# A change to a kernel

A Trainium2 kernel in Tile for eight cores. Each change is traced through the code before it is run; then its result is given, and at the end why.

## The inputs

From the reference program:

~~~python
kernel_name = 'mk_seq_postln_d1_jaxref_r4_8d1ddb'
~~~

The reference program's inputs, by name, type and shape, before any split over the cores:

~~~text
L0_attn_x: bfloat16 [4, 1024, 512]
L0_attn_Wq: bfloat16 [512, 1024]
L0_attn_Wk: bfloat16 [512, 256]
L0_attn_Wv: bfloat16 [512, 256]
L0_attn_Wo: bfloat16 [1024, 512]
L0_attn_lambda_q1: bfloat16 [32]
L0_attn_lambda_k1: bfloat16 [32]
L0_attn_lambda_q2: bfloat16 [32]
L0_attn_lambda_k2: bfloat16 [32]
L0_attn_gn_w: bfloat16 [1024]
L0_attn_gn_b: bfloat16 [1024]
L0_ffn_W_up: bfloat16 [2048, 512]
L0_ffn_W_gate: bfloat16 [2048, 512]
L0_ffn_W_down: bfloat16 [512, 2048]
~~~

## The kernel

This version passes the check below. Parts that the changes do not touch are left out, as marked.

~~~python
import math
import ml_dtypes
import numpy as np
import concourse.bass as bass
import concourse.tile as tile
from concourse import mybir
BF = mybir.dt.bfloat16
F32 = mybir.dt.float32
I32 = mybir.dt.int32
ACT = mybir.ActivationFunctionType
ALU = mybir.AluOpType
AX = mybir.AxisListType
ENG = mybir.EngineType
GROUP = [list(range(8))]
T = 1024
# ... lines 16 to 18 left out
def input_shard_spec():
    j = ("core_b", "hbm")
    r = ("core_a", "core_b", "hbm")
    return {
        "L0_attn_Wq": (None, j),
        "L0_attn_Wk": (None, j),
        "L0_attn_Wv": (None, j),
# ... lines 26 to 31 left out
def _tables():
    d = np.arange(128) % 32
    inv = 1.0 / 10000.0 ** ((d // 2) * 2 / 32.0)
    ang = inv[:, None] * np.arange(T)[None, :]
    cossin = np.concatenate([np.cos(ang), np.sin(ang)], axis=1)
    rot = np.zeros((128, 128), np.float32)
    for p in range(0, 128, 2):
        rot[p + 1, p] = -1.0
        rot[p, p + 1] = 1.0
    ident = np.eye(128, dtype=np.float32)
    blk = np.kron(np.eye(2), np.ones((64, 64))).astype(np.float32) / 64.0
    bf = ml_dtypes.bfloat16
    return cossin.astype(bf), np.concatenate([rot, ident], axis=1).astype(bf), blk
def kernel(tc, ins, outs):
    nc = tc.nc
    x = ins["L0_attn_x"]
    out = outs[0]
    cossin_np, rotid_np, blk_np = _tables()
    cs_d = nc.inline_tensor(cossin_np, name="cs_tab")
    ri_d = nc.inline_tensor(rotid_np, name="ri_tab")
    bo_d = nc.inline_tensor(blk_np, name="bo_tab")
    with (
        tc.tile_pool(name="const", bufs=1) as cp,
        tc.tile_pool(name="big", bufs=5) as bp,
# ... lines 56 to 103 stand in the diff
        neghalf = cp.tile([128, 2], F32, name="neghalf")
        nc.gpsimd.memset(neghalf[:], -0.5)
        onesf = cp.tile([128, 128], F32, name="onesf")
        nc.gpsimd.memset(onesf[:], 1.0 / (2048 * 512))
        one1 = cp.tile([128, 1], F32, name="one1")
        nc.gpsimd.memset(one1[:], 1.0)
        vaug = []
        for b in range(2):
            va = cp.tile([128, 8, 65], BF, name=f"va{b}")
            nc.gpsimd.memset(va[:, :, 64:65], 1.0)
            vaug.append(va)
        wk = cp.tile([128, 4, 2, 64], BF, name="wk")
        for c in range(2):
            nc.vector.tensor_copy(out=wk[:, :, c, :], in_=wk1[:])
        pwarm = psS.tile([128, 2, 512], F32, tag="S", name="pwarm")
# ... lines 119 to 137 stand in the diff
                else:
                    pp = psM.tile([128, 512], F32, tag="m", name=f"pp{b}{h}{blk}")
# ... lines 140 to 157 stand in the diff
                nc.tensor.matmul(pr, lhsT=rot, rhs=qs[:], start=True, stop=True)
# ... lines 159 to 204 stand in the diff
            nc.vector.tensor_reduce(out=tot[:], in_=W["allp"][:].rearrange("p r f -> p f r"), axis=AX.X, op=ALU.add)
            pw = psM.tile([128, 512], F32, tag="m", name="pw")
            nc.tensor.matmul(pw[:, 0:3], lhsT=onesf[:], rhs=tot[:], start=True, stop=True)
            sc = cp.tile([128, 3], F32, name="wsc")
            nc.vector.tensor_scalar(out=sc[:], in0=pw[:, 0:3], scalar1=1e-8, scalar2=None, op0=ALU.add)
            th = cp.tile([128, 2, 3], F32, name="wth")
            nc.vector.tensor_scalar(out=th[:, 0, :], in0=sc[:], scalar1=0.5, scalar2=None, op0=ALU.mult)
            nc.vector.tensor_scalar(out=th[:, 1, :], in0=sc[:], scalar1=-0.5, scalar2=None, op0=ALU.mult)
            ssum = cp.tile([128, 1], F32, name="ssum")
            nc.vector.tensor_tensor(out=ssum[:], in0=sc[:, 1:2], in1=sc[:, 2:3], op=ALU.mult)
# ... lines 215 to 222 stand in the diff
            tq = wnat[:, n, :]
            na, nb = (2, 4) if n < 2 else (4, 2)
            ws = W["wsend"][:, n * 1024 : (n + 1) * 1024].rearrange("p (k a c) -> p a k c", k=nb, a=na)
            ni = na // 2
            pt = psM.tile([128, ni, nb, 128], BF, tag="m", name=f"wtp{n}{half}")
            for i in range(ni):
                for k in range(nb):
                    s = ((half * ni + i) * nb + k) * 128
                    nc.tensor.transpose(pt[:, i, k, :], tq[:, s : s + 128], ident)
            nc.vector.tensor_copy(out=ws[:, half * ni : (half + 1) * ni, :, :], in_=pt[:])
        def ternary_send():
            wall = cp.tile([128, 8, 3072], BF, name="wall")
            with tc.collective(replica_groups=GROUP, shared_outs=[wall[:]], sems=1) as cc:
                (s0,) = cc.sems
                inc = cc.remote_dma_broadcast_einops(wall[:], W["wsend"][:], remote_sem=s0, repeat="R p f -> S p R f")
                cc.wait_inc(s0, inc, acquire=[wall[:]])
            W["wall"] = wall
        OTs = [bp.tile([128, 2, T], BF, tag="OT", bufs=2, name=f"OT{b}") for b in range(2)]
# ... lines 241 to 249 stand in the diff
        NS = len(steps)
        Stile, etile, accs = {}, {}, {}
        def scores(u):
            b, i, blk, j0, n = steps[u]
            qr = qk[b]
            S = [psS.tile([128, 2, 512], F32, tag="S", name=f"S{u}_{p}") for p in range(2)]
            for jj in range(n):
                j = j0 + jj
                for rg in range(4):
                    ps = slice(rg * 32, rg * 32 + 32)
                    nc.tensor.matmul(
                        S[rg // 2][:, rg % 2, jj * 128 : (jj + 1) * 128],
                        lhsT=qr[ps, 2, j * 128 : (j + 1) * 128],
                        rhs=qr[ps, blk, i * 128 : (i + 1) * 128],
                        start=True, stop=True, skip_group_check=True,
                    )
            Stile[u] = S
        def exps(u, p):
            b, i, blk, j0, n = steps[u]
            e = wp.tile([128, 2, 512], BF, tag="e", bufs=6, name=f"e{u}_{p}")
            nc.scalar.activation(out=e[:, :, 0 : n * 128], in_=Stile[u][p][:, :, 0 : n * 128], func=ACT.Exp, scale=SCALE)
            if j0 + n == i + 1:
                dg = e[:, :, (n - 1) * 128 : n * 128]
                nc.gpsimd.affine_select(out=dg, in_=dg, pattern=[[0, 2], [1, 128]], compare_op=ALU.is_ge, fill=0.0, base=0, channel_multiplier=-1)
            etile[u, p] = e
        def av(u, p):
            b, i, blk, j0, n = steps[u]
            if j0 == 0 and p == 0:
                accs[b, i, blk] = psM.tile([128, 4, 65], F32, tag="m", name=f"acc{b}{i}{blk}")
            acc = accs[b, i, blk]
            e = etile.pop((u, p))
            for jj in range(n):
                for m in range(2):
                    nc.tensor.matmul(
                        acc[:, 2 * p + m, :],
                        lhsT=e[:, m, jj * 128 : (jj + 1) * 128],
                        rhs=vaug[b][:, j0 + jj, :],
                        start=(j0 == 0 and jj == 0 and p == 0 and m == 0),
                        stop=(j0 + jj == i),
                        skip_group_check=True,
                    )
            if p == 1 and j0 + n == i + 1:
                finish_block(b, i, blk, acc)
        def finish_block(b, i, blk, acc):
            if blk == 0:
                Os[b, i] = wp.tile([128, 2, 128], BF, tag="O", bufs=3, name=f"O{b}{i}")
            O = Os[b, i]
            rl = rls[b][:, 2 * i + blk, :]
            nc.vector.reciprocal(out=rl, in_=acc[:, :, 64])
            nrm = wp.tile([128, 2, 2, 64], F32, tag="nrm", name=f"nrm{b}{i}{blk}")
            nc.vector.tensor_tensor(out=nrm[:].rearrange("p a m f -> p (a m) f"), in0=acc[:, :, 0:64], in1=rl[:, :, None].to_broadcast([128, 4, 64]), op=ALU.mult)
            nc.vector.scalar_tensor_tensor(
                out=O[:, blk, :].rearrange("p (a f) -> p a f", a=2),
                in0=nrm[:, :, 1, :], scalar=nlam[:, 0:1], in1=nrm[:, :, 0, :], op0=ALU.mult, op1=ALU.add,
            )
        def transpose_O(b, i):
            O, OT = Os.pop((b, i)), OTs[b]
            po = psM.tile([128, 2, 128], BF, tag="m", name=f"po{b}{i}")
# ... lines 308 to 316 stand in the diff
            nc.vector.tensor_reduce(out=ext[:, 0:1], in_=flat, axis=AX.X, op=ALU.min)
            nc.vector.tensor_reduce(out=ext[:, 1:2], in_=flat, axis=AX.X, op=ALU.max)
            nc.vector.tensor_scalar(out=ext[:, 0:1], in0=ext[:, 0:1], scalar1=RL_LO, scalar2=None, op0=ALU.is_lt)
            bad = cp.tile([128, 1], F32, name=f"bad{b}")
            nc.vector.scalar_tensor_tensor(out=bad[:], in0=ext[:, 1:2], scalar=RL_HI, in1=ext[:, 0:1], op0=ALU.is_gt, op1=ALU.add)
            pb = psM.tile([1, 1], F32, tag="m", name=f"pb{b}")
            nc.tensor.matmul(pb[:], lhsT=bad[:], rhs=one1[:], start=True, stop=True)
            flag = cp.tile([1, 1], I32, name=f"flag{b}")
            nc.vector.tensor_copy(out=flag[:], in_=pb[:])
            rv = nc.values_load(flag[0:1, 0:1], skip_runtime_bounds_check_because="only compared with zero")
            with tc.If(rv > 0):
                exact_attention(b)
        def exact_attention(b):
            qr, va, OT = qk[b], vaug[b], OTs[b]
            qflat = qr[:].rearrange("p c t -> p (c t)")
            OTflat = OT[:].rearrange("p c t -> p (c t)")
            sx = bp.tile([128, T], F32, tag="big", name=f"xs{b}")
            xe = bp.tile([128, 2, T], BF, tag="big", name=f"xe{b}")
            msk = bp.tile([128, 2 * T], F32, tag="big", name=f"xk{b}")
            mx = wp.tile([128, 1], F32, tag="xm", bufs=1, name=f"xm{b}")
            rl = wp.tile([128, 4], F32, tag="xrl", bufs=1, name=f"xrl{b}")
            nrm = wp.tile([128, 2, 2, 64], F32, tag="xn", bufs=1, name=f"xn{b}")
            O = wp.tile([128, 128], BF, tag="xO", bufs=1, name=f"xO{b}")
            qsel = wp.tile([128, 128], BF, tag="xq", bufs=1, name=f"xq{b}")
            nc.gpsimd.memset(msk[:], 0.0)
            nc.gpsimd.affine_select(out=msk[:], in_=msk[:], pattern=[[-1, 2 * T]], compare_op=ALU.is_ge, fill=-3.0e38, base=T, channel_multiplier=1)
            with tc.For_i(0, 2) as blk:
                with tc.For_i(0, 8) as i:
                    acc = psM.tile([128, 4, 65], F32, tag="m", name=f"xacc{b}")
                    nc.vector.tensor_copy(out=qsel[:], in_=qflat[:, bass.ds(blk * T + i * 128, 128)])
                    for rg in range(4):
                        ps = slice(rg * 32, rg * 32 + 32)
                        for h in range(2):
                            Sx = psM.tile([128, 512], F32, tag="m", name=f"xS{b}{rg}{h}")
                            nc.tensor.matmul(Sx[:], lhsT=qsel[ps, :], rhs=qr[ps, 2, h * 512 : (h + 1) * 512], start=True, stop=True)
                            nc.vector.tensor_tensor(out=sx[:, h * 512 : (h + 1) * 512], in0=Sx[:], in1=msk[:, bass.ds(T - i * 128 + h * 512, 512)], op=ALU.add)
                        nc.vector.tensor_reduce(out=mx[:], in_=sx[:], axis=AX.X, op=ALU.max)
                        nc.vector.tensor_scalar(out=sx[:], in0=sx[:], scalar1=mx[:, 0:1], scalar2=None, op0=ALU.subtract)
                        nc.scalar.activation(out=xe[:, 0, :], in_=sx[:], func=ACT.Exp, scale=SCALE)
                        pt = psM.tile([128, 8, 128], BF, tag="m", name=f"xp{b}{rg}")
                        for j in range(8):
                            nc.tensor.transpose(pt[:, j, :], xe[:, 0, j * 128 : (j + 1) * 128], ident)
                        nc.vector.tensor_copy(out=xe[:, 1, :], in_=pt[:].rearrange("p a b -> p (a b)"))
                        for j in range(8):
                            nc.tensor.matmul(acc[:, rg, :], lhsT=xe[:, 1, j * 128 : (j + 1) * 128], rhs=va[:, j, :], start=(rg == 0 and j == 0), stop=(j == 7), skip_group_check=True)
                    nc.vector.reciprocal(out=rl[:], in_=acc[:, :, 64])
                    nc.vector.tensor_tensor(out=nrm[:].rearrange("p a m f -> p (a m) f"), in0=acc[:, :, 0:64], in1=rl[:, :, None].to_broadcast([128, 4, 64]), op=ALU.mult)
                    nc.vector.scalar_tensor_tensor(
                        out=O[:].rearrange("p (a f) -> p a f", a=2),
                        in0=nrm[:, :, 1, :], scalar=nlam[:, 0:1], in1=nrm[:, :, 0, :], op0=ALU.mult, op1=ALU.add,
                    )
                    po = psM.tile([128, 128], BF, tag="m", name=f"xpo{b}")
                    nc.tensor.transpose(po[:], O[:], ident)
                    nc.vector.tensor_copy(out=OTflat[:, bass.ds(blk * T + i * 128, 128)], in_=po[:])
            for q in range(2):
                for blk in range(2):
                    nc.vector.bn_stats(out=bst[b][:, blk, q, :], in_=OT[:, blk, q * 512 : (q + 1) * 512])
        def group_norm_send(b):
            OT = OTs[b]
            mv = cp.tile([128, 2, 2], F32, name=f"mv{b}")
            for blk in range(2):
                nc.vector.bn_aggr(out=mv[:, blk, :], in_=bst[b][:, blk, :, :].rearrange("p a b -> p (a b)"))
            sq = cp.tile([128, 2, 1], F32, name=f"sq{b}")
            nc.vector.tensor_tensor(out=sq[:], in0=mv[:, :, 0:1], in1=mv[:, :, 0:1], op=ALU.mult)
            nc.vector.tensor_tensor(out=mv[:, :, 1:2], in0=mv[:, :, 1:2], in1=sq[:], op=ALU.add)
            pg = psM.tile([128, 512], F32, tag="m", name=f"pg{b}")
            nc.tensor.matmul(pg[:, 0:4], lhsT=bones[:], rhs=mv[:].rearrange("p a b -> p (a b)"), start=True, stop=True)
            gs = cp.tile([128, 2, 2], F32, name=f"gs{b}")
            nc.vector.tensor_copy(out=gs[:].rearrange("p a b -> p (a b)"), in_=pg[:, 0:4])
            gv = cp.tile([128, 2], F32, name=f"gv{b}")
            nc.vector.tensor_tensor(out=gv[:], in0=gs[:, :, 0], in1=gs[:, :, 0], op=ALU.mult)
            nc.vector.tensor_tensor(out=gv[:], in0=gs[:, :, 1], in1=gv[:], op=ALU.subtract)
            nc.vector.tensor_scalar(out=gv[:], in0=gv[:], scalar1=1e-5, scalar2=None, op0=ALU.add)
            nc.gpsimd.tensor_tensor(out=gv[:], in0=gv[:], in1=neghalf[:], op=ALU.pow)
            ga = cp.tile([128, 2], F32, name=f"ga{b}")
            nc.vector.tensor_tensor(out=ga[:], in0=gv[:], in1=gn08[:, 0, :], op=ALU.mult)
            gc = cp.tile([128, 2], F32, name=f"gc{b}")
            nc.vector.tensor_tensor(out=gc[:], in0=gs[:, :, 0], in1=ga[:], op=ALU.mult)
            nc.vector.tensor_tensor(out=gc[:], in0=gn08[:, 1, :], in1=gc[:], op=ALU.subtract)
            snd = bp.tile([128, 8, 256], BF, tag="snd", bufs=2, name=f"snd{b}")
            for blk in range(2):
                nc.vector.tensor_scalar(
                    out=snd[:, :, blk * 128 : (blk + 1) * 128],
                    in0=OT[:, blk, :].rearrange("p (r t) -> p r t", r=8),
                    scalar1=ga[:, blk : blk + 1], scalar2=gc[:, blk : blk + 1], op0=ALU.mult, op1=ALU.add,
                )
            rcv = cp.tile([128, 8, 256], BF, name=f"rcv{b}")
            col = tc.collective(replica_groups=GROUP, shared_outs=[rcv[:]], sems=1)
            cc = col.__enter__()
            (s0,) = cc.sems
            inc = cc.remote_dma_broadcast_einops(rcv[:], snd[:], remote_sem=s0, rearrange="R p S f -> S p R f")
            rcvs[b] = rcv
            def arrive():
                cc.wait_inc(s0, inc, acquire=[rcv[:]])
                col.__exit__(None, None, None)
            return arrive
        rcvs = {}
        def layernorm(u, o, nm):
            st = wp.tile([128, 6], F32, tag="lnst", name=f"lnst{nm}")
            nc.vector.bn_stats(out=st[:], in_=u)
            mv = wp.tile([128, 2], F32, tag="lnmv", name=f"lnmv{nm}")
            nc.vector.bn_aggr(out=mv[:], in_=st[:])
            rs = wp.tile([128, 1], F32, tag="lnrs", name=f"lnrs{nm}")
            nc.vector.tensor_scalar(out=rs[:], in0=mv[:, 1:2], scalar1=1e-5, scalar2=None, op0=ALU.add)
            nc.gpsimd.tensor_tensor(out=rs[:], in0=rs[:], in1=neghalf[:, 0:1], op=ALU.pow)
            nc.vector.tensor_scalar(out=o, in0=u, scalar1=mv[:, 0:1], scalar2=rs[:, 0:1], op0=ALU.subtract, op1=ALU.mult)
        class Ffn:
            def __init__(self, b):
                self.b = b
                self.x1 = cp.tile([128, 2, 512], BF, name=f"x1{b}")
                self.x1T = cp.tile([128, 4, 256], BF, name=f"x1T{b}")
                self.hid = None
                self.y2 = cp.tile([128, 2, 512], BF, name=f"y2{b}")
                self.oall = {}
            def wo_half(self, g, half):
                b, rcv = self.b, rcvs[self.b]
                if half == 0:
                    self.py = psM.tile([128, 512], F32, tag="m", name=f"py{b}{g}")
                for k in range(4 * half, 4 * half + 4):
                    s, blk = g * 4 + k // 2, k % 2
                    nc.tensor.matmul(self.py[:], lhsT=rcv[:, s, blk * 128 : (blk + 1) * 128], rhs=wo[:, k, :], start=(k == 0), stop=(k == 7))
                if half == 1:
                    u = wp.tile([128, 512], F32, tag="u", name=f"u{b}{g}")
                    nc.vector.tensor_tensor(out=u[:], in0=self.py[:], in1=xres[:, 2 * g + b, :], op=ALU.add)
                    layernorm(u[:], self.x1[:, g, :], f"a{b}{g}")
            def pose(self, g):
                b = self.b
                pt = psM.tile([128, 4, 128], BF, tag="m", name=f"px{b}{g}")
                for k in range(4):
                    nc.tensor.transpose(pt[:, k, :], self.x1[:, g, k * 128 : (k + 1) * 128], ident)
                nc.vector.tensor_copy(out=self.x1T[:, :, g * 128 : (g + 1) * 128], in_=pt[:])
            def expert(self, r, eb, dense):
                b, wall, th_ = self.b, W["wall"], W["th"]
                if self.hid is None:
                    self.hid = bp.tile([128, 16, 256], BF, tag="big", name=f"hid{b}")
                nb = 2 if dense else 1
                N = nb * 256
                if dense:
                    pu = psS.tile([128, 2, 512], F32, tag="S", name=f"pu{b}{r}")
                else:
                    pu = psM.tile([128, 2, 256], F32, tag="m", name=f"pu{b}{r}{eb}")
                for w in range(2):
                    for q in range(nb):
                        for k in range(4):
                            o = w * 1024 + k * 256 + (eb + q) * 128
                            nc.tensor.matmul(
                                pu[:, w, q * 256 : (q + 1) * 256], lhsT=wall[:, r, o : o + 128], rhs=self.x1T[:, k, :],
                                start=(k == 0 and (dense or w == 0) and (q == 0)), stop=(k == 3), skip_group_check=True,
                            )
                th = wp.tile([128, 512], F32, tag="th", name=f"th{b}{r}{eb}")
                nc.scalar.activation(out=th[:, 0:N], in_=pu[:, 0, :], func=ACT.Tanh, scale=th_[:, 0, 0:1])
                ug = wp.tile([128, 512], F32, tag="ug", name=f"ug{b}{r}{eb}")
                nc.vector.scalar_tensor_tensor(out=ug[:, 0:N], in0=th[:, 0:N], scalar=1.0, in1=pu[:, 0, :], op0=ALU.add, op1=ALU.mult)
                nc.vector.tensor_tensor(out=self.hid[:, 2 * r + eb : 2 * r + eb + nb, :].rearrange("p a t -> p (a t)"), in0=ug[:, 0:N], in1=pu[:, 1, :], op=ALU.mult)
            def down(self, g, quarter):
                b, wall = self.b, W["wall"]
                if quarter == 0:
                    self.pd = psM.tile([128, 512], F32, tag="m", name=f"pd{b}{g}")
                for k in range(4 * quarter, 4 * quarter + 4):
                    nc.tensor.matmul(self.pd[:], lhsT=self.hid[:, k, g * 128 : (g + 1) * 128], rhs=wall[:, k // 2, 2048 + (k % 2) * 512 : 2048 + (k % 2) * 512 + 512], start=(k == 0), stop=(k == 15))
                if quarter == 3:
                    z = wp.tile([128, 512], F32, tag="u", name=f"z{b}{g}")
                    nc.vector.scalar_tensor_tensor(out=z[:], in0=self.pd[:], scalar=W["ssum"][:, 0:1], in1=self.x1[:, g, :], op0=ALU.mult, op1=ALU.add)
                    layernorm(z[:], self.y2[:, g, :], f"b{b}{g}")
            def gather_out(self, g):
                oall = bp.tile([128, 8, 512], BF, tag="big", name=f"oall{self.b}{g}")
                col = tc.collective(replica_groups=GROUP, shared_outs=[oall[:]], sems=1)
                cc = col.__enter__()
                (s0,) = cc.sems
                inc = cc.remote_dma_broadcast_einops(oall[:], self.y2[:, g, :], remote_sem=s0, repeat="R p f -> S p R f")
                def store():
                    cc.wait_inc(s0, inc, acquire=[oall[:]])
# ... lines 489 to 576 stand in the diff
            ffn1.expert(r, 0, True)
        for g in range(2):
            for q in range(4):
                ffn1.down(g, q)
            ffn1.gather_out(g)()
~~~

## The check

Each version is built for the chip and then run in the instruction-level simulator with its race detector on. The run must end, and the outputs must be finite and agree with the reference within bounds. A version can fail by a data race, a semaphore race, a deadlock, NaN or inf, wrong values, a read of memory that it has not written, or a refusal by the build. The simulator fills memory that was never written with NaN and refuses most reads of bytes that still belong to an earlier tile. Tile gives a tile its slot at its first write; tiles of one tag take their slots in the order in which the code first writes them, while other ready work may be reordered; a deadlock over slots is found when the kernel is built.

## Change 1, to the kernel above

~~~diff
--- before.py
+++ after.py
@@ -56,48 +56,50 @@
         tc.tile_pool(name="work", bufs=2) as wp,
         tc.tile_pool(name="psS", bufs=3, space=bass.MemoryType.PSUM) as psS,
         tc.tile_pool(name="psM", bufs=2, space=bass.MemoryType.PSUM) as psM,
-        tc.manual_schedule(engines={ENG.PE, ENG.Activation, ENG.Pool}),
+        tc.manual_schedule(engines={ENG.PE, ENG.Activation, ENG.Pool, ENG.DVE}),
     ):
         pid = nc.sync.partition_id()
+        xt = [bp.tile([128, 8, 512], BF, tag="big", name=f"x{b}") for b in range(2)]
+        xsrc = [x[bass.ds((pid // 4) * 2 + b, 1), :, :].rearrange("o (n p) d -> p (o n) d", p=128) for b in range(2)]
+        cs_src = cs_d[:, :].rearrange("p (c t) -> p c t", c=2)
         rotid = cp.tile([128, 256], BF, name="rotid")
-        nc.scalar.dma_start(out=rotid[:], in_=ri_d[:, :])
         rot = rotid[:, 0:128]
         ident = rotid[:, 128:256]
-        xt = [bp.tile([128, 8, 512], BF, tag="big", name="x0"), None]
-        def load_x(b):
-            src = x[bass.ds((pid // 4) * 2 + b, 1), :, :].rearrange("o (n p) d -> p (o n) d", p=128)
-            for h in range(4):
-                nc.sync.dma_start(out=xt[b][:, 2 * h : 2 * h + 2, :], in_=src[:, 2 * h : 2 * h + 2, :])
         wk1 = cp.tile([128, 4, 64], BF, name="wk1")
-        nc.scalar.dma_start(out=wk1[:], in_=ins["L0_attn_Wk"][:, :].rearrange("(k p) f -> p k f", p=128))
         wq = cp.tile([128, 4, 256], BF, name="wq")
-        nc.scalar.dma_start(out=wq[:], in_=ins["L0_attn_Wq"][:, :].rearrange("(k p) f -> p k f", p=128))
-        load_x(0)
+        wv = cp.tile([128, 4, 64], BF, name="wv")
         cs = cp.tile([128, 2, T], BF, name="cs")
-        for h in range(2):
-            nc.sync.dma_start(out=cs[:, :, h * 512 : (h + 1) * 512], in_=cs_d[:, :].rearrange("p (c t) -> p c t", c=2)[:, :, h * 512 : (h + 1) * 512])
-        wv = cp.tile([128, 4, 64], BF, name="wv")
-        nc.sync.dma_start(out=wv[:], in_=ins["L0_attn_Wv"][:, :].rearrange("(k p) f -> p k f", p=128))
         wnat = bp.tile([128, 4, 1024], BF, tag="big", name="wnat")
         wu_n = wnat[:, 0, :].rearrange("p (n d) -> p n d", n=2)
         wg_n = wnat[:, 1, :].rearrange("p (n d) -> p n d", n=2)
         wd_n = wnat[:, 2, :].rearrange("p (n d) -> p n d", n=4)
+        lam4 = cp.tile([128, 4, 32], BF, name="lam4")
+        gnwb = cp.tile([128, 2, 2], BF, name="gnwb")
+        bones = cp.tile([128, 128], F32, name="bones")
+        wo = cp.tile([128, 8, 512], BF, name="wo")
+        xres = cp.tile([128, 4, 512], BF, name="xres")
+        nc.scalar.dma_start(out=rotid[:], in_=ri_d[:, :])
+        nc.scalar.dma_start(out=wk1[:], in_=ins["L0_attn_Wk"][:, :].rearrange("(k p) f -> p k f", p=128))
+        nc.scalar.dma_start(out=wq[:], in_=ins["L0_attn_Wq"][:, :].rearrange("(k p) f -> p k f", p=128))
+        def load_x(b, n0):
+            for n in range(n0, n0 + 4, 2):
+                nc.sync.dma_start(out=xt[b][:, n : n + 2, :], in_=xsrc[b][:, n : n + 2, :])
+        load_x(0, 0)
+        nc.sync.dma_start(out=cs[:, :, 0:512], in_=cs_src[:, :, 0:512])
+        nc.sync.dma_start(out=wv[:], in_=ins["L0_attn_Wv"][:, :].rearrange("(k p) f -> p k f", p=128))
+        load_x(0, 4)
+        nc.sync.dma_start(out=cs[:, :, 512:T], in_=cs_src[:, :, 512:T])
+        for n, k in enumerate(("q1", "k1", "q2", "k2")):
+            nc.sync.dma_start(out=lam4[:, n, :], in_=ins["L0_attn_lambda_" + k][None, :].to_broadcast([128, 32]))
         nc.sync.dma_start(out=wu_n, in_=ins["L0_ffn_W_up"][:, :].rearrange("(n p) d -> p n d", p=128))
         nc.sync.dma_start(out=wg_n, in_=ins["L0_ffn_W_gate"][:, :].rearrange("(n p) d -> p n d", p=128))
         nc.sync.dma_start(out=wd_n, in_=ins["L0_ffn_W_down"][:, :].rearrange("(n p) e -> p n e", p=128))
-        lam4 = cp.tile([128, 4, 32], BF, name="lam4")
-        for n, k in enumerate(("q1", "k1", "q2", "k2")):
-            nc.sync.dma_start(out=lam4[:, n, :], in_=ins["L0_attn_lambda_" + k][None, :].to_broadcast([128, 32]))
-        xt[1] = bp.tile([128, 8, 512], BF, tag="big", name="x1")
-        load_x(1)
-        gnwb = cp.tile([128, 2, 2], BF, name="gnwb")
+        load_x(1, 0)
+        load_x(1, 4)
         nc.sync.dma_start(out=gnwb[:, 0, :], in_=ins["L0_attn_gn_w"][:].rearrange("(b p) -> p b", p=128))
         nc.sync.dma_start(out=gnwb[:, 1, :], in_=ins["L0_attn_gn_b"][:].rearrange("(b p) -> p b", p=128))
-        bones = cp.tile([128, 128], F32, name="bones")
         nc.sync.dma_start(out=bones[:], in_=bo_d[:, :])
-        wo = cp.tile([128, 8, 512], BF, name="wo")
         nc.sync.dma_start(out=wo[:], in_=ins["L0_attn_Wo"][:, :].rearrange("(k p) d -> p k d", p=128))
-        xres = cp.tile([128, 4, 512], BF, name="xres")
         nc.sync.dma_start(out=xres[:], in_=x[:, bass.ds(pid * 128, 128), :].rearrange("b p d -> p b d"))
         warm = cp.tile([128, 512], BF, name="warm")
         nc.vector.memset(warm[:], 0.0)
@@ -119,19 +121,23 @@
         for n in range(10):
             nc.tensor.matmul(pwarm[:, n % 2, :], lhsT=warm[:, 0:128], rhs=warm[:], start=True, stop=True)
         qk = [cp.tile([128, 3, T], BF, name=f"qr{b}") for b in range(2)]
-        def project_units(b, dense):
-            xT = bp.tile([128, 4, T], BF, tag="big", name=f"xT{b}")
-            qr, va = qk[b], vaug[b]
-            state = {}
-            def xpose(n):
+        class Project:
+            def __init__(self, b):
+                self.b = b
+                self.xT = bp.tile([128, 4, T], BF, tag="big", name=f"xT{b}")
+                self.state = {}
+            def xpose(self, n, act=False):
+                b = self.b
                 pt = psM.tile([128, 4, 128], BF, tag="m", name=f"pt{b}_{n}")
                 for k in range(4):
                     nc.tensor.transpose(pt[:, k, :], xt[b][:, n, k * 128 : (k + 1) * 128], ident)
-                if dense and n % 2:
-                    nc.scalar.copy(out=xT[:, :, n * 128 : (n + 1) * 128], in_=pt[:])
+                dst = self.xT[:, :, n * 128 : (n + 1) * 128]
+                if act:
+                    nc.scalar.copy(out=dst, in_=pt[:])
                 else:
-                    nc.vector.tensor_copy(out=xT[:, :, n * 128 : (n + 1) * 128], in_=pt[:])
-            def proj(h, blk):
+                    nc.vector.tensor_copy(out=dst, in_=pt[:])
+            def proj(self, h, blk, dense=False):
+                b = self.b
                 if dense:
                     pp = psS.tile([128, 2, 512], F32, tag="S", name=f"pp{b}{h}{blk}")
                     dst, rdst = pp[:, 0, :], pp[:, 1, :]
@@ -140,18 +146,19 @@
                     dst, rdst = pp[:], None
                 for k in range(4):
                     w = wk[:, k, :, :] if blk == 2 else wq[:, k, blk * 128 : (blk + 1) * 128]
-                    nc.tensor.matmul(dst, lhsT=w, rhs=xT[:, k, h * 512 : (h + 1) * 512], start=(k == 0), stop=(k == 3))
+                    nc.tensor.matmul(dst, lhsT=w, rhs=self.xT[:, k, h * 512 : (h + 1) * 512], start=(k == 0), stop=(k == 3))
                 qs = wp.tile([128, 512], BF, tag="qs", bufs=3, name=f"qs{b}{h}{blk}")
                 if dense:
                     nc.scalar.copy(out=qs[:], in_=dst)
                 else:
                     nc.vector.tensor_copy(out=qs[:], in_=dst)
                 t1 = wp.tile([128, 512], BF, tag="t1", name=f"t1{b}{h}{blk}")
-                eng = nc.vector if dense else nc.gpsimd
+                eng = nc.vector if b == 0 else nc.gpsimd
                 eng.tensor_tensor(out=t1[:], in0=qs[:], in1=cs[:, 0, h * 512 : h * 512 + 512], op=ALU.mult)
-                state[h, blk] = (qs, t1, rdst)
-            def rope(h, blk):
-                qs, t1, pr = state.pop((h, blk))
+                self.state[h, blk] = (qs, t1, rdst)
+            def rope(self, h, blk):
+                b, qr = self.b, qk[self.b]
+                qs, t1, pr = self.state.pop((h, blk))
                 if pr is None:
                     prt = psM.tile([128, 512], F32, tag="m", name=f"pr{b}{h}{blk}")
                     pr = prt[:]
@@ -159,46 +166,43 @@
                 t2 = wp.tile([128, 512], BF, tag="t2", name=f"t2{b}{h}{blk}")
                 nc.vector.tensor_tensor(out=t2[:], in0=pr, in1=cs[:, 1, h * 512 : h * 512 + 512], op=ALU.mult)
                 nc.vector.tensor_tensor(out=qr[:, blk, h * 512 : (h + 1) * 512], in0=t1[:], in1=t2[:], op=ALU.add)
-            def vproj(half):
-                if half == 0:
-                    state["pv"] = psM.tile([128, 8, 64], F32, tag="m", name=f"pv{b}")
-                pv = state["pv"]
-                for n in range(4 * half, 4 * half + 4):
+            def vproj(self, h):
+                b = self.b
+                pv = psM.tile([128, 4, 64], F32, tag="m", name=f"pv{b}{h}")
+                for n in range(4):
                     for k in range(4):
-                        nc.tensor.matmul(pv[:, n, :], lhsT=xT[:, k, n * 128 : (n + 1) * 128], rhs=wv[:, k, :], start=(n == 0 and k == 0), stop=(k == 3), skip_group_check=True)
-                if half == 1:
-                    nc.vector.tensor_copy(out=va[:, :, 0:64], in_=pv[:])
-            def vboth():
-                vproj(0)
-                vproj(1)
-            order = [lambda n=n: xpose(n) for n in range(4)]
-            seq = [(h, blk) for h in range(2) for blk in (2, 0, 1)]
-            for n, (h, blk) in enumerate(seq):
-                if n == 1:
-                    order += [lambda n=n: xpose(n) for n in range(4, 8)] if not dense else []
-                order.append(lambda h=h, blk=blk: proj(h, blk))
-                if n >= 1:
-                    order.append(lambda p=seq[n - 1]: rope(*p))
-                if dense and n < 3:
-                    for m in ((4, 5), (6,), (7,))[n]:
-                        order.append(lambda m=m: xpose(m))
-                if n == 3:
-                    order.append(vboth)
-            order.append(lambda p=seq[-1]: rope(*p))
-            return order
+                        nc.tensor.matmul(pv[:, n, :], lhsT=self.xT[:, k, (4 * h + n) * 128 : (4 * h + n + 1) * 128], rhs=wv[:, k, :], start=(n == 0 and k == 0), stop=(k == 3), skip_group_check=True)
+                nc.vector.tensor_copy(out=vaug[b][:, 4 * h : 4 * h + 4, 0:64], in_=pv[:])
+            def half_dense(self, h):
+                for n in range(4):
+                    self.xpose(4 * h + n, act=n % 2 == 1)
+                self.proj(h, 2, True)
+                self.proj(h, 0, True)
+                self.rope(h, 2)
+                self.proj(h, 1, True)
+                self.rope(h, 0)
+                self.vproj(h)
+                self.rope(h, 1)
+            def half_units(self, h):
+                u = [lambda n=n: self.xpose(4 * h + n) for n in range(4)]
+                u.append(lambda: self.proj(h, 2))
+                u.append(lambda: self.vproj(h))
+                u.append(lambda: self.rope(h, 2))
+                u.append(lambda: self.proj(h, 0))
+                u.append(lambda: self.rope(h, 0))
+                u.append(lambda: self.proj(h, 1))
+                u.append(lambda: self.rope(h, 1))
+                return u
         W = {}
-        def ternary_abs():
-            part = cp.tile([128, 3], F32, name="wpart")
-            for n in range(3):
-                nc.scalar.activation(out=wnat[:, 3, :], in_=wnat[:, n, :], func=ACT.Abs, accum_out=part[:, n : n + 1])
-            W["part"] = part
+        W["part"] = cp.tile([128, 3], F32, name="wpart")
+        def ternary_abs(n):
+            nc.scalar.activation(out=wnat[:, 3, :], in_=wnat[:, n, :], func=ACT.Abs, accum_out=W["part"][:, n : n + 1])
         def ternary_gather():
             allp = cp.tile([128, 8, 3], F32, name="allp")
             with tc.collective(replica_groups=GROUP, shared_outs=[allp[:]], sems=1) as cc:
                 (s0,) = cc.sems
                 inc = cc.remote_dma_broadcast_einops(allp[:], W["part"][:], remote_sem=s0, repeat="R p f -> S p R f")
-                W["pend"] = lambda: cc.wait_inc(s0, inc, acquire=[allp[:]])
-                W["pend"]()
+                cc.wait_inc(s0, inc, acquire=[allp[:]])
             W["allp"] = allp
         def ternary_scale():
             tot = cp.tile([128, 3], F32, name="wtot")
@@ -215,8 +219,9 @@
             nc.vector.tensor_tensor(out=ssum[:], in0=ssum[:], in1=th[:, 0, 0:1], op=ALU.mult)
             W["th"], W["ssum"] = th, ssum
             W["wsend"] = bp.tile([128, 3072], BF, tag="big", name="wsend")
-        def ternary_quant(n):
-            w, c, th = wnat[:, n, :], wnat[:, 3, :], W["th"]
+        def ternary_quant(n, half):
+            sl = slice(half * 512, half * 512 + 512)
+            w, c, th = wnat[:, n, sl], wnat[:, 3, sl], W["th"]
             nc.vector.tensor_scalar(out=c, in0=w, scalar1=th[:, 1, n : n + 1], scalar2=None, op0=ALU.is_lt)
             nc.vector.scalar_tensor_tensor(out=w, in0=w, scalar=th[:, 0, n : n + 1], in1=c, op0=ALU.is_gt, op1=ALU.subtract)
         def ternary_pose(n, half):
@@ -241,9 +246,10 @@
         bst = [cp.tile([128, 2, 2, 6], F32, name=f"bst{b}") for b in range(2)]
         rls = [cp.tile([128, 16, 4], F32, name=f"rl{b}") for b in range(2)]
         Os = {}
+        seen = [set(), set()]
         steps = []
         for b in range(2):
-            for i in range(8):
+            for i in (range(8), (4, 5, 6, 7, 3, 2, 1, 0))[b]:
                 for blk in range(2):
                     for j0 in range(0, i + 1, 4):
                         steps.append((b, i, blk, j0, min(4, i + 1 - j0)))
@@ -308,9 +314,11 @@
             for blk in range(2):
                 nc.tensor.transpose(po[:, blk, :], O[:, blk, :], ident)
             nc.vector.tensor_copy(out=OT[:, :, i * 128 : (i + 1) * 128], in_=po[:])
-            if i % 4 == 3:
+            seen[b].add(i)
+            q = i // 4
+            if all(4 * q + r in seen[b] for r in range(4)):
                 for blk in range(2):
-                    nc.vector.bn_stats(out=bst[b][:, blk, i // 4, :], in_=OT[:, blk, (i - 3) * 128 : (i + 1) * 128])
+                    nc.vector.bn_stats(out=bst[b][:, blk, q, :], in_=OT[:, blk, q * 512 : (q + 1) * 512])
         def guard(b):
             ext = cp.tile([128, 2], F32, name=f"ext{b}")
             flat = rls[b][:].rearrange("p a m -> p (a m)")
@@ -489,88 +497,106 @@
                     col.__exit__(None, None, None)
                     nc.sync.dma_start(out=out[2 * g + self.b, :, :].rearrange("(r p) d -> p r d", p=128), in_=oall[:])
                 return store
-        p0 = project_units(0, True)
-        for f in p0:
-            f()
+        P0, P1 = Project(0), Project(1)
+        P0.half_dense(0)
         lprod = cp.tile([128, 2, 32], F32, name="lprod")
-        nc.vector.tensor_tensor(out=lprod[:], in0=lam4[:, 0:4:2, :], in1=lam4[:, 1:4:2, :], op=ALU.mult)
         lsum = cp.tile([128, 2], F32, name="lsum")
-        nc.vector.tensor_reduce(out=lsum[:], in_=lprod[:], axis=AX.X, op=ALU.add)
         lexp = cp.tile([128, 2], F32, name="lexp")
-        nc.scalar.activation(out=lexp[:], in_=lsum[:], func=ACT.Exp)
         nlam = cp.tile([128, 1], F32, name="nlam")
-        nc.vector.tensor_tensor(out=nlam[:], in0=lexp[:, 1:2], in1=lexp[:, 0:1], op=ALU.subtract)
-        nc.vector.tensor_scalar(out=nlam[:], in0=nlam[:], scalar1=-0.2, scalar2=None, op0=ALU.add)
         gn08 = cp.tile([128, 2, 2], F32, name="gn08")
-        nc.vector.tensor_scalar(out=gn08[:], in0=gnwb[:], scalar1=0.8, scalar2=None, op0=ALU.mult)
-        ternary_abs()
+        def lambdas():
+            nc.vector.tensor_tensor(out=lprod[:], in0=lam4[:, 0:4:2, :], in1=lam4[:, 1:4:2, :], op=ALU.mult)
+            nc.vector.tensor_reduce(out=lsum[:], in_=lprod[:], axis=AX.X, op=ALU.add)
+            nc.scalar.activation(out=lexp[:], in_=lsum[:], func=ACT.Exp)
+            nc.vector.tensor_tensor(out=nlam[:], in0=lexp[:, 1:2], in1=lexp[:, 0:1], op=ALU.subtract)
+            nc.vector.tensor_scalar(out=nlam[:], in0=nlam[:], scalar1=-0.2, scalar2=None, op0=ALU.add)
         ffn0, ffn1 = Ffn(0), Ffn(1)
-        fill = []
+        fill = [(0, f) for f in P0.half_units(1)]
+        body = P1.half_units(0) + P1.half_units(1)
+        tern = [ternary_scale]
+        for n in range(3):
+            for h in range(2):
+                tern.append(lambda n=n, h=h: ternary_quant(n, h))
+            for h in range(2):
+                tern.append(lambda n=n, h=h: ternary_pose(n, h))
+        tern.append(ternary_send)
+        mix = []
+        bi = ti = 0
+        while bi < len(body) or ti < len(tern):
+            if ti * len(body) <= bi * len(tern) and ti < len(tern):
+                mix.append(tern[ti])
+                ti += 1
+            else:
+                mix.append(body[bi])
+                bi += 1
+        fill += [(8, f) for f in mix]
+        late = []
+        def pop(u):
+            for q in (late, fill):
+                if q and q[0][0] <= u:
+                    q.pop(0)[1]()
+                    return True
+            return False
+        def ends_block(st):
+            return st[3] + st[4] == st[1] + 1
         scores(0)
-        pending = {}
+        arrive = [None, None]
         for u in range(NS):
             b, i, blk, j0, n = steps[u]
             exps(u, 0)
             exps(u, 1)
-            if u == 1:
+            if u == 0:
+                lambdas()
+            if 1 <= u <= 3:
+                ternary_abs(u - 1)
+            if u == 5:
                 ternary_gather()
-                p1 = project_units(1, False)
-                fill += p1[:4]
-                fill += [ternary_scale]
-                rest = [lambda n=n, h=h: ternary_pose(n, h) for n in range(3) for h in range(2)]
-                quant = [lambda n=n: ternary_quant(n) for n in range(3)]
-                mid = []
-                for q in range(3):
-                    mid += [quant[q], rest[2 * q], rest[2 * q + 1]]
-                mid.append(ternary_send)
-                body = p1[4:]
-                while body or mid:
-                    if body:
-                        fill.append(body.pop(0))
-                    if mid:
-                        fill.append(mid.pop(0))
+            if u == 20:
+                nc.vector.tensor_scalar(out=gn08[:], in0=gnwb[:], scalar1=0.8, scalar2=None, op0=ALU.mult)
             if u + 1 < NS:
                 scores(u + 1)
+            if u < 24:
+                pop(u)
+            elif late:
+                pop(u)
             if u > 0:
                 av(u - 1, 1)
-                pb, pi, pblk, pj0, pn = steps[u - 1]
-                if pblk == 1 and pj0 + pn == pi + 1:
-                    fill.insert(0, lambda pb=pb, pi=pi: transpose_O(pb, pi))
-            if u == 27:
+                pb, pi, pblk = steps[u - 1][:3]
+                if pblk == 1 and ends_block(steps[u - 1]):
+                    late.append((u + 1, lambda pb=pb, pi=pi: transpose_O(pb, pi)))
+            if u == 26:
+                assert not late and not fill
                 guard(0)
-                pending[0] = group_norm_send(0)
+                arrive[0] = group_norm_send(0)
             if u == 30:
-                pending.pop(0)()
-                for g in range(2):
-                    fill += [lambda g=g, h=h: ffn0.wo_half(g, h) for h in range(2)]
-                fill += [lambda: ffn0.pose(0), lambda: ffn0.pose(1)]
-                fill += [lambda r=r, e=e: ffn0.expert(r, e, False) for r in range(8) for e in range(2)]
-            left = 24 - u if u < 24 else 1
-            take = max(1, -(-len(fill) // max(1, left))) if u < 24 else 1
-            for _ in range(take):
-                if fill:
-                    fill.pop(0)()
+                arrive[0]()
+                fill += [(0, lambda g=g, h=h: ffn0.wo_half(g, h)) for g in range(2) for h in range(2)]
+                fill += [(0, lambda: ffn0.pose(0)), (0, lambda: ffn0.pose(1))]
+                fill += [(0, lambda r=r, e=e: ffn0.expert(r, e, False)) for r in range(8) for e in range(2)]
+            if u < 24 or (u < NS - 8 and fill):
+                pop(u)
+                if u < 24:
+                    left = 2 * (23 - u) + 2
+                    while len([f for f in fill if f[0] <= u]) > left:
+                        pop(u)
             av(u, 0)
         av(NS - 1, 1)
-        transpose_O(1, 7)
-        for f in fill[:2]:
-            f()
-        fill = fill[2:]
+        while late:
+            pop(NS)
+        transpose_O(1, 0)
         guard(1)
-        arrive1 = group_norm_send(1)
-        for f in fill:
-            f()
+        arrive[1] = group_norm_send(1)
+        while fill:
+            pop(NS)
         for g in range(2):
             for q in range(4):
                 ffn0.down(g, q)
-        arrive1()
+        arrive[1]()
         for g in range(2):
             for h in range(2):
                 ffn1.wo_half(g, h)
-        st00 = ffn0.gather_out(0)
-        st00()
-        st01 = ffn0.gather_out(1)
-        st01()
+        ffn0.gather_out(0)()
+        ffn0.gather_out(1)()
         ffn1.pose(0)
         ffn1.pose(1)
         for r in range(8):
~~~

### Trace

1. Hunk list, in order.
   - Setup: adds `ENG.DVE` to `tc.manual_schedule`. Moves the tile declarations up and reorders the sync-queue loads of x, cs, wv, lam4 and the FFN weights. Touches tag "big" (bufs not altered).
   - `Project` replaces `project_units`. It touches psM tag "m", psS tag "S", `xT`, `qk[b]` and `vaug[b]`. `vproj` is split by half into `[128, 4, 64]` tiles.
   - `ternary_abs(n)` runs per matrix. `ternary_gather` loses its lambda. `ternary_quant(n, half)` works on 512-column halves.
   - `steps`: batch 1 now takes i in the order 4, 5, 6, 7, 3, 2, 1, 0. `seen` gates `bn_stats`.
   - Main loop: `fill` holds (key, unit) pairs. A new queue `late` holds the O transposes. `pop` is called before and after `av(u - 1, 1)`.

2. Setup. x0, wnat and x1 each have DMA writes before their readers. The write order in "big" is x0, wnat, x1, xT0, xT1, five tiles for `bufs=5`. wsend comes sixth. It is first written in `ternary_pose`, which follows the whole of `P0.half_units(1)` in `fill`, and that list holds the last readers of x0 and xT0. A slot is therefore free for it, and no cycle arises here.

3. `ternary_quant` by halves: `w, c` are the same 512 columns of `wnat[:, n, sl]` and `wnat[:, 3, sl]`. Both halves are queued before `ternary_pose(n, 0)`. `wnat[:, 3, :]` was last used as the Abs output at u = 1..3, earlier in the program. The values agree with the full-width version.

4. `vproj(h)`: 4·64 fp32 is 1 KiB, inside one bank. `start` is set only at n = 0, k = 0. By the Trainium skill's PSUM page, that clears the bank's bits, so the later column groups overwrite on their first matmul and then add. The copy goes to `vaug[b][:, 4*h : 4*h+4, 0:64]`, and column 64 keeps its ones. The indices are sound.

5. Count of steps. Batch 0: i = 0..3 give 2 each and i = 4..7 give 4 each, so 8 + 16 = 24 (u = 0..23). Batch 1 is also 24, so NS = 48. It starts with i = 4 at u = 24..27, i = 5 at 28..31, i = 6 at 32..35 and i = 7 at 36..39.

6. Count of `fill`. P0 contributes 11 units with key 0. `body` has 22. `tern` has 1 + 12 + 1 = 14. So `mix` has 36 with key 8. Two pops a trip empty the 11 by u = 6 (late pops at u = 3 and 5 take one each). From u = 8, `left = 2 * (23 - u) + 2` leaves 32 at u = 8, 30 at u = 9, 6 at u = 21, 4 at u = 22 and 2 at u = 23. Trips 24 and 25 take one each through `u < NS - 8 and fill`. The last batch 0 transpose has key 25 and goes at u = 25. So `assert not late and not fill` holds at u = 26.

7. Does batch 1 have its q and k when `scores(24)` is written in trip 23? That call stands before the pop of trip 23, so 32 of the 36 units have run. The interleave puts tern[12] at bi = 19 and tern[13] at bi = 21, so the units ahead of body[19] number 19 + 13 = 32. body[11..21] is four xposes, proj(1,2), vproj(1), rope(1,2), proj(1,0), rope(1,0), proj(1,1), rope(1,1). Hence body[19] is `rope(1, 0)`, the writer of `qr[:, 0, 512:1024]`. steps[24] is (1, 4, 0, 0, 4), with `rhs=qr[ps, blk, i * 128 : (i + 1) * 128]` = columns 512:640 of block 0. The read is traced one unit ahead of its only writer, so these bytes have not been written at that matmul. This is a real fault, met in simulation if the build succeeds.

8. psM has `bufs=2`, and all its tiles here carry tag "m". Can three be live? Around batch 0, an early pop in trip u meets the acc of step u-1 and uses the one other slot. proj, rope, vproj and transpose units each free their tile before the next needs it, because the DVE copies come in the same order. No cycle up to u = 29.

9. Trips from u = 30, where units with a tile held across pops enter: `self.py = psM.tile(...)` is written in `wo_half(g, 0)` and last read in `wo_half(g, 1)`.
   - u = 28: steps[27] ended i = 4, so `late` gets key 29. It is popped at u = 29.
   - u = 30: `fill` gets the wo units. The second pop runs wo_half(0, 0), so py is live. Then `av(30, 0)` opens acc(1,5,1). Two are live.
   - u = 31: `late` is empty, and the second pop runs wo_half(0, 1), which releases py.
   - u = 32: `av(31, 1)` finishes acc(1,5,1), since 4 + 2 == 6. `late` gets (33, transpose_O(1, 5)). The second pop finds key 33 > 32, so it runs wo_half(1, 0) and the new py takes a slot. `av(32, 0)` has steps[32] = (1, 6, 0, 0, 4), j0 = 0, p = 0, so acc(1,6,0) takes the other.
   - u = 33: after `scores(34)`, `elif late: pop(u)` finds 33 <= 33 and runs `transpose_O(1, 5)`, whose `po` wants a third slot.

10. Can either holder let go before po? py needs the matmuls of wo_half(1, 1), written at the second pop of u = 33, behind the transpose on PE. acc(1,6,0) ends at j0 + n = 4 + 3 == 7, in `av(33, 1)` at u = 34, also behind it. PE is in `manual_schedule`, so those matmuls cannot move ahead of the transpose. The transpose waits for a slot that only later PE work frees, which is a closed cycle. The old code inserted the transpose after `av(u - 1, 1)` had freed acc and before `av(u, 0)` opened the next, so py and po fitted in two.

11. Remaining places. `gn08` is written at u = 20, before group_norm_send at 26. `nlam` is written by `lambdas()` at u = 0, before the first `finish_block` at u = 1. `seen` completes half 1 (`q` = 1) first in batch 1 and half 0 at `transpose_O(1, 0)`, before `guard(1)`.

12. Weighing: two certain faults. The slot cycle of steps 9 and 10 depends only on the written order and is met while the kernel is built. The unwritten q read of step 7 would be met only in simulation, after the build. The forecast is a deadlock over psM slots at transpose_O(1, 5).

Verdict before the run: it deadlocks (chance of passing: 3 in 100).

### Result

The version deadlocked.

~~~text
concourse.bass_interp.DeadlockException: Deadlock detected!
Tile po15_2043 (needed by I-2044, InstMatmult from kernel.py::315) is waiting for a slot of tag 'm' of pool 'psM' (bufs=2); all of that tag's slots are held by acc160_2010, py01_2005.
If the tiles on a line above must be live at the same time, raise bufs= for their tag or give some of them another tag.
Core 0, ins I-2045, InstMatmult from kernel.py::315 deadlocked waiting for instruction I-2044, InstMatmult from kernel.py::315 to start in instruction I-2045
Core 0, ins I-2046, InstTensorCopy from kernel.py::316 deadlocked waiting for instruction I-2045, InstMatmult from kernel.py::315 to complete in instruction I-2046
Core 0, ins I-2046, InstTensorCopy from kernel.py::316 deadlocked waiting for instruction I-2044, InstMatmult from kernel.py::315 to complete in instruction I-2046
Core 0, ins I-2047, InstMatmult from kernel.py::289 deadlocked waiting for instruction I-2045, InstMatmult from kernel.py::315 to start in instruction I-2047
Core 0, ins I-2048, InstMatmult from kernel.py::289 deadlocked waiting for instruction I-2047, InstMatmult from kernel.py::289 to start in instruction I-2048
Core 0, ins I-2049, InstMatmult from kernel.py::289 deadlocked waiting for instruction I-2047, InstMatmult from kernel.py::289 to start in instruction I-2049
Core 0, ins I-2051, InstMatmult from kernel.py::289 deadlocked waiting for instruction I-2049, InstMatmult from /opt
~~~

## Trying a fix

Steps 9 and 10 found it: `po15_2043`, needed by I-2044, waits while `acc160_2010` and `py01_2005` hold both `psM` slots. One unit must open and release `py`. Step 7's unwritten q read is mended too; `scores(26)` likewise precedes `rope(1, 1)`, so trip 22 must empty `fill`.

~~~diff
--- before.py
+++ after.py
@@ -571,5 +571,5 @@
             if u == 30:
                 arrive[0]()
-                fill += [(0, lambda g=g, h=h: ffn0.wo_half(g, h)) for g in range(2) for h in range(2)]
+                fill += [(0, lambda g=g: (ffn0.wo_half(g, 0), ffn0.wo_half(g, 1))) for g in range(2)]
                 fill += [(0, lambda: ffn0.pose(0)), (0, lambda: ffn0.pose(1))]
                 fill += [(0, lambda r=r, e=e: ffn0.expert(r, e, False)) for r in range(8) for e in range(2)]
@@ -577,5 +577,5 @@
                 pop(u)
                 if u < 24:
-                    left = 2 * (23 - u) + 2
+                    left = 2 * max(0, 22 - u)
                     while len([f for f in fill if f[0] <= u]) > left:
                         pop(u)
~~~

No `py` stays open across a pop, so each transpose finds one `psM` slot beside the open acc. The new bound runs eight units in trip 8 and leaves 28, then none after trip 22, before `scores(24)`; `max` keeps the loop from spinning at u = 23. Those units release their tiles one by one. The remaining risk is the tail after trip 33, which the failed build never reached, and a race visible only in simulation. Chance of passing: 84 in 100.

The patched version passed the check.

The run confirms that the patched build closes and the simulation ends with agreeing outputs; it was not run on a chip. The patch cures the fault and gives up a pop between the `wo_half` halves and slack in the quota: four units in trips 8 to 22, and two in trip 23. Neither hunk was tested alone. "One unit must open and release `py`" and "trip 22 must empty `fill`" overstate: running `wo_half(1, 1)` before the transpose would do, and the units after `rope(1, 0)` could wait until trip 24.

## Why change 1 failed

The trace had the cycle right. The rule, a tile held across a pop counts against `bufs` beside the open acc, comes from the code and the message. Before the change, `fill.insert(0, ...)` after `av(u - 1, 1)` put the transpose where the old acc was freed and the next not yet opened.

The second fault has its own rule: a unit paced by quota has to be written before the first read of its output, here a `scores` call.

On a chip. The build stops while the instructions are being ordered, so no program exists and nothing reaches a chip.

The trace in hindsight. Steps 9 and 10 decided it, and they hold: 24 steps per batch, 11 + 36 units and two slots of tag "m".

Step 7's second fault is real in the code, but no run showed it, since the failing version stopped in the build. It has a twin that the trace left out: `scores(26)`, in trip 25, precedes `rope(1, 1)`, popped later in that trip. The patched version has neither, since its bound of `2 * max(0, 22 - u)` empties `fill` by the end of trip 22.

To carry over. When a change moves a work unit across the point where an accumulator closes, list every tile of that tag still open there, including those held between two queued halves, and compare the count with `bufs`. When units are paced by a quota, count the units still queued at the line where each read is written, and check that the writer of its bytes is not among them.
